# A change to a kernel

A Trainium2 kernel in Tile. Each change is traced through the code before it is run; then its result is given, and at the end why.

## The inputs

From the reference program:

~~~python
kernel_name = 'mk_adaln_d1_jaxref_r8_268de6'
~~~

The reference program's inputs, by name, type and shape:

~~~text
L0_attn_x: float32 [4, 512, 128]
L0_attn_norm_w: float32 [128]
L0_attn_in_w: float32 [512, 128]
L0_attn_in_b: float32 [512]
L0_attn_dwa_k: float32 [256, 1, 4]
L0_attn_dwa_b: float32 [256]
L0_attn_A: float32 [256, 16]
L0_attn_Bm: float32 [16, 256]
L0_attn_sym_k: float32 [256, 1, 9]
L0_attn_sym_b: float32 [256]
L0_attn_pw_w: float32 [256, 256]
L0_attn_pw_b: float32 [256]
L0_attn_ha_w: float32 [128, 256]
L0_attn_ha_b: float32 [128]
L0_attn_hb_w: float32 [128, 256]
L0_attn_hb_b: float32 [128]
L0_attn_fuse_w: float32 [256, 256]
L0_attn_fuse_b: float32 [256]
L0_attn_out_w: float32 [128, 256]
L0_attn_out_b: float32 [128]
L0_ffn_router_w: float32 [160, 128]
L0_ffn_expert_bias: float32 [160]
L0_ffn_w_gate: float32 [160, 64, 128]
L0_ffn_w_down: float32 [160, 128, 64]
L0_ffn_w_gate_shared: float32 [64, 128]
L0_ffn_w_down_shared: float32 [128, 64]
L0_c: float32 [4, 128]
L0_wmod: float32 [128, 768]
~~~

## The kernel

This version passes the check below.

~~~python
from contextlib import ExitStack
import concourse.bass as bass
import concourse.tile as tile
from concourse import mybir
from concourse._compat import with_exitstack
from concourse.bass import ds, ts
from concourse.masks import make_identity
F32 = mybir.dt.float32
BF16 = mybir.dt.bfloat16
AF = mybir.ActivationFunctionType
ALU = mybir.AluOpType
AX = mybir.AxisListType
PSUM = bass.MemoryType.PSUM
P = 128
B, L, D = 4, 512, 128
DI, DS, DC = 256, 16, 4
KS = 2 * DC + 1
PAD = KS // 2
E, INTER, TOPK = 160, 64, 8
ROUTED_SCALE = 2.5
NBLK = E * INTER // P
NW = 8
BPW = NBLK // NW
NCH, ECH = 4, E // 4
JCH = ECH // 2
NT = L // P
VECS = {}
MATS = {}
def _columns(table, widths):
    at = 0
    for name, n in widths:
        table[name] = slice(at, at + n)
        at += n
    return at
NVEC = _columns(
    VECS,
    [
        ("cT", B), ("norm_w", 1), ("in_b", 4), ("dwa_k", 2 * DC), ("dwa_b", 2), ("sym_k", 2 * KS),
        ("sym_b", 2), ("pw_b", 2), ("ha_b", 1), ("hb_b", 1), ("fuse_b", 2), ("out_b", 1),
    ],
)
NMAT = _columns(
    MATS,
    [
        ("in_wT", 2 * DI), ("A", 2 * DS), ("BmT", 2 * DS), ("pw_w", 2 * DI), ("ha_wT", DI),
        ("hb_wT", DI), ("fuse_wT", 2 * DI), ("out_wT", 2 * D), ("router_wT", E), ("w_gsT", INTER),
    ],
)
@with_exitstack
def adaln_block(ctx: ExitStack, tc: tile.TileContext, xT, vecs, wmod, mats, ebias, w_gT, w_dT, w_dsT, outT):
    nc = tc.nc
    const = ctx.enter_context(tc.tile_pool(name="const", bufs=1))
    work = ctx.enter_context(tc.tile_pool(name="work", bufs=2))
    moe = ctx.enter_context(tc.tile_pool(name="moe", bufs=3))
    ps_a = ctx.enter_context(tc.tile_pool(name="ps_a", bufs=2, space=PSUM))
    ps_h = ctx.enter_context(tc.tile_pool(name="ps_h", bufs=2, space=PSUM))
    ps_b = ctx.enter_context(tc.tile_pool(name="ps_b", bufs=2, space=PSUM))
    ps_o = ctx.enter_context(tc.tile_pool(name="ps_o", bufs=2, space=PSUM))
    vec = const.tile([P, NVEC], F32, name="vec")
    nc.sync.dma_start(vec, vecs)
    x_sb = []
    for b in range(B):
        t = const.tile([P, L], F32, tag=f"x{b}", name=f"x{b}")
        x_sb.append(t)
    nc.sync.dma_start(x_sb[0], xT[:, ts(0, L)])
    wmod_sb = const.tile([P, 6 * D], F32, name="wmod_sb")
    nc.scalar.dma_start(wmod_sb, wmod)
    mat = const.tile([P, NMAT], F32, name="mat")
    nc.sync.dma_start(mat, mats)
    eb = const.tile([P, E], F32, name="eb")
    nc.scalar.dma_start(eb, ebias.partition_broadcast(P))
    wds = const.tile([INTER, D], F32, name="wds")
    nc.scalar.dma_start(wds, w_dsT)
    wg_sb, wd_sb = [], []
    for i in range(NW):
        wg = const.tile([P, BPW * P], F32, tag=f"wg{i}", name=f"wg{i}")
        nc.sync.dma_start(wg, w_gT[:, ts(i, BPW * P)])
        wg_sb.append(wg)
        wd = const.tile([P, BPW, D], F32, tag=f"wd{i}", name=f"wd{i}")
        nc.sync.dma_start(wd, w_dT[:, ds(i * BPW, BPW), :])
        wd_sb.append(wd)
        if i < B - 1:
            nc.sync.dma_start(x_sb[i + 1], xT[:, ts(i + 1, L)])
    def v(name, i=0):
        at = VECS[name].start + i
        return vec[:, at : at + 1]
    def m(name):
        return mat[:, MATS[name]]
    ident = const.tile([P, P], F32, name="ident")
    make_identity(nc, ident)
    ident16 = const.tile([P, P], BF16, name="ident16")
    nc.vector.tensor_copy(ident16, ident)
    ones = const.tile([P, P], F32, name="ones")
    nc.vector.memset(ones, 1.0)
    mean = const.tile([P, P], F32, name="mean")
    nc.vector.memset(mean, 1.0 / D)
    eps_ln = const.tile([P, 1], F32, name="eps_ln")
    nc.vector.memset(eps_ln, 1e-5)
    eps_rms = const.tile([P, 1], F32, name="eps_rms")
    nc.vector.memset(eps_rms, 1e-6)
    sel = const.tile([3 * ECH, JCH, P], BF16, name="sel")
    nc.gpsimd.memset(sel, 0.0)
    sel4 = sel.rearrange("p j (e r) -> p j e r", e=2)
    for part in range(3):
        nc.gpsimd.affine_select(
            out=sel4, in_=sel4, compare_op=ALU.not_equal, fill=1.0, base=-part * ECH,
            pattern=[[-2, JCH], [-1, 2], [0, INTER]], channel_multiplier=1,
        )
    vals = []
    for i in range(2):
        t = const.tile([P, 2, L + 2 * PAD], F32, tag=f"vals{i}", name=f"vals{i}")
        nc.vector.memset(t[:, :, 0:PAD], 0.0)
        nc.vector.memset(t[:, :, PAD + L :], 0.0)
        vals.append(t)
    silu_c = const.tile([P, B], F32, name="silu_c")
    nc.scalar.activation(silu_c, vec[:, VECS["cT"]], AF.Silu)
    pm = ps_a.tile([P, 512], F32, tag="a", name="pm")
    for k in range(6):
        nc.tensor.matmul(pm[:, ts(k, B)], wmod_sb[:, ts(k, D)], silu_c, start=True, stop=True)
    mod = const.tile([P, 6, B], F32, name="mod")
    nc.vector.tensor_copy(mod.rearrange("p k b -> p (k b)"), pm[:, : 6 * B])
    for k in (1, 4):
        nc.vector.tensor_scalar_add(mod[:, k, :], mod[:, k, :], 1.0)
    for k in (2, 5):
        g = mod[:, k, :]
        sign = work.tile([P, B], F32, tag="sign", name=f"sign{k}")
        nc.vector.tensor_scalar(sign, g, 0.0, 2.0, ALU.is_ge, ALU.mult)
        size = work.tile([P, B], F32, tag="size", name=f"size{k}")
        nc.vector.tensor_scalar_mul(size, g, -1.0)
        nc.vector.tensor_max(size, size, g)
        nc.vector.tensor_scalar_max(size, size, 0.25)
        nc.vector.scalar_tensor_tensor(g, sign, -1.0, size, ALU.add, ALU.mult)
    BmT = m("BmT").rearrange("p (c s) -> p c s", c=2)
    A = m("A").rearrange("p (c s) -> p c s", c=2)
    pw_w = m("pw_w").rearrange("p (c d) -> p c d", c=2)
    ha_wT = m("ha_wT").rearrange("p (c f) -> p c f", c=2)
    hb_wT = m("hb_wT").rearrange("p (c f) -> p c f", c=2)
    fuse_wT = m("fuse_wT").rearrange("p (c o) -> p c o", c=2)
    out_wT = m("out_wT").rearrange("p (c o) -> p c o", c=2)
    in_wT = m("in_wT")
    pf = ps_a.tile([P, 512], F32, tag="a", name="pf")
    for c in range(2):
        nc.tensor.matmul(pf[:, 0:DS], ha_wT[:, c, :], BmT[:, c, :], start=(c == 0), stop=(c == 1))
    g1 = const.tile([P, DS], F32, name="g1")
    nc.vector.tensor_copy(g1, pf[:, 0:DS])
    pf = ps_a.tile([P, 512], F32, tag="a", name="pf2")
    for c in range(2):
        nc.tensor.matmul(pf[:, 0:DI], hb_wT[:, c, :], pw_w[:, c, :], start=(c == 0), stop=(c == 1))
    hpw = const.tile([P, DI], F32, name="hpw")
    nc.vector.tensor_copy(hpw, pf[:, 0:DI])
    pf = ps_a.tile([P, 512], F32, tag="a", name="pf3")
    for c in range(2):
        nc.tensor.matmul(pf[:, 0:1], hb_wT[:, c, :], v("pw_b", c), start=(c == 0), stop=(c == 1))
    bias_b = const.tile([P, 1], F32, name="bias_b")
    nc.vector.tensor_add(bias_b, pf[:, 0:1], v("hb_b"))
    pf = ps_a.tile([P, 512], F32, tag="a", name="pf4")
    nc.tensor.matmul(pf[0:DS, 0:DI], g1, fuse_wT[:, 0, :], start=True, stop=True)
    w_low = const.tile([DS, DI], F32, name="w_low")
    nc.vector.tensor_copy(w_low, pf[0:DS, 0:DI])
    w_sym = const.tile([P, 2, DI], F32, name="w_sym")
    bias_y = const.tile([P, 2], F32, name="bias_y")
    for c in range(2):
        pf = ps_a.tile([P, 512], F32, tag="a", name=f"pf5_{c}")
        nc.tensor.matmul(pf[:, 0:DI], hpw[:, ts(c, P)], fuse_wT[:, 1, :], start=True, stop=True)
        nc.vector.tensor_copy(w_sym[:, c, :], pf[:, 0:DI])
    for c in range(2):
        pf = ps_a.tile([P, 512], F32, tag="a", name=f"pf6_{c}")
        nc.tensor.matmul(pf[:, 0:1], fuse_wT[:, 0, ts(c, P)], v("ha_b"), start=True, stop=False)
        nc.tensor.matmul(pf[:, 0:1], fuse_wT[:, 1, ts(c, P)], bias_b, start=False, stop=True)
        nc.vector.tensor_add(bias_y[:, c : c + 1], pf[:, 0:1], v("fuse_b", c))
    def rsqrt_mean(sq, eps, name):
        stat = ps_a.tile([P, 512], F32, tag="a", name=f"stat_{name}")
        for c in range(NT):
            nc.tensor.matmul(stat[:, c : c + 1], sq[:, ts(c, P)], mean[:, 0:1], start=True, stop=True)
        rs = work.tile([P, NT], F32, tag="rs", name=f"rs_{name}")
        nc.scalar.activation(rs, stat[:, 0:NT], AF.Sqrt, bias=eps)
        nc.vector.reciprocal(rs, rs)
        diag = work.tile([P, NT, P], F32, tag="diag", name=f"diag_{name}")
        nc.vector.tensor_mul(
            diag,
            ident.unsqueeze(1).to_broadcast([P, NT, P]),
            rs.unsqueeze(2).to_broadcast([P, NT, P]),
        )
        bc = ps_a.tile([P, 512], F32, tag="a", name=f"rsbc_{name}")
        nc.tensor.matmul(bc, ones, diag.rearrange("p c t -> p (c t)"), start=True, stop=True)
        return bc
    def modulated_norm(x, scale, shift, out, name):
        mu = ps_a.tile([P, 512], F32, tag="a", name=f"mu_{name}")
        nc.tensor.matmul(mu, mean, x, start=True, stop=True)
        xc = work.tile([P, L], F32, tag="xc", name=f"xc_{name}")
        nc.vector.tensor_sub(xc, x, mu)
        sq = work.tile([P, L], F32, tag="sq", name=f"sq_{name}")
        nc.scalar.activation(sq, xc, AF.Square)
        yield
        bc = rsqrt_mean(sq, eps_ln, name)
        yield
        nc.vector.tensor_mul(xc, xc, bc)
        nc.scalar.activation(out, xc, AF.Identity, bias=shift, scale=scale)
        yield
    ready = {}
    def mixer_and_router(b):
        x = x_sb[b]
        def md(k):
            return mod[:, k, b : b + 1]
        h = work.tile([P, L], F32, tag="h", name=f"h{b}")
        yield from modulated_norm(x, md(1), md(0), h, f"a{b}")
        sq = work.tile([P, L], F32, tag="sq", name=f"sqh{b}")
        nc.scalar.activation(sq, h, AF.Square)
        yield
        bc = rsqrt_mean(sq, eps_rms, f"r{b}")
        yield
        hn = work.tile([P, L], F32, tag="hn", name=f"hn{b}")
        nc.vector.scalar_tensor_tensor(hn, h, v("norm_w"), bc, ALU.mult, ALU.mult)
        yield
        val = vals[b % 2]
        gate = work.tile([P, 2, L], F32, tag="gate", name=f"gate{b}")
        for o in (2, 3, 0, 1):
            ph = ps_a.tile([P, 512], F32, tag="a", name=f"ph{b}_{o}")
            nc.tensor.matmul(ph, in_wT[:, ts(o, P)], hn, start=True, stop=True)
            if o < 2:
                nc.scalar.activation(gate[:, o, :], ph, AF.Sigmoid, bias=v("in_b", o))
            else:
                nc.scalar.activation(val[:, o - 2, PAD : PAD + L], ph, AF.Identity, bias=v("in_b", o))
            if o % 2:
                yield
        def conv(out, c, kernel, taps, bias, at):
            nc.vector.tensor_scalar(
                out, val[:, c, at : at + L], v(kernel, c * taps), v(bias, c), ALU.mult, ALU.add
            )
            for k in range(1, taps):
                nc.vector.scalar_tensor_tensor(
                    out, val[:, c, at + k : at + k + L], v(kernel, c * taps + k), out, ALU.mult, ALU.add
                )
                if k % 3 == 0:
                    yield
        a = work.tile([P, 2, L], F32, tag="a", name=f"a{b}", bufs=1)
        for c in range(2):
            yield from conv(a[:, c, :], c, "dwa_k", DC, "dwa_b", PAD - 1)
        s = work.tile([P, 2, L], F32, tag="s", name=f"s{b}", bufs=1)
        for c in range(2):
            yield from conv(s[:, c, :], c, "sym_k", KS, "sym_b", 0)
            nc.scalar.activation(s[:, c, :], s[:, c, :], AF.Silu)
        plow = ps_a.tile([P, 512], F32, tag="a", name=f"plow{b}")
        for c in range(2):
            nc.tensor.matmul(plow[0:DS, :], A[:, c, :], a[:, c, :], start=(c == 0), stop=(c == 1))
        low = work.tile([DS, L], F32, tag="low", name=f"low{b}", bufs=1)
        nc.scalar.copy(low, plow[0:DS, :])
        yield
        y = work.tile([P, 2, L], F32, tag="y", name=f"y{b}", bufs=1)
        for o in range(2):
            py = ps_a.tile([P, 512], F32, tag="a", name=f"py{b}_{o}")
            for c in range(2):
                nc.tensor.matmul(py, w_sym[:, c, ts(o, P)], s[:, c, :], start=(c == 0), stop=False)
            nc.tensor.matmul(py, w_low[:, ts(o, P)], low, start=False, stop=True)
            nc.vector.scalar_tensor_tensor(
                y[:, o, :], py, bias_y[:, o : o + 1], gate[:, o, :], ALU.add, ALU.mult
            )
            yield
        po = ps_a.tile([P, 512], F32, tag="a", name=f"po{b}")
        for c in range(2):
            nc.tensor.matmul(po, out_wT[:, c, :], y[:, c, :], start=(c == 0), stop=(c == 1))
        nc.vector.scalar_tensor_tensor(h, po, v("out_b"), h, ALU.add, ALU.add)
        x1 = work.tile([P, L], F32, tag="x1", name=f"x1_{b}")
        nc.vector.scalar_tensor_tensor(x1, h, md(2), x, ALU.mult, ALU.add)
        yield
        h2 = work.tile([P, L], F32, tag="h2", name=f"h2_{b}")
        yield from modulated_norm(x1, md(4), md(3), h2, f"f{b}")
        prob = work.tile([P, NT, E], F32, tag="prob", name=f"prob{b}", bufs=1)
        for half in range(2):
            pl = ps_a.tile([P, 512], F32, tag="a", name=f"pl{b}_{half}")
            for i in range(2):
                t = 2 * half + i
                nc.tensor.matmul(pl[:, ts(i, E)], h2[:, ts(t, P)], m("router_wT"), start=True, stop=True)
            nc.vector.tensor_add(
                prob[:, ds(2 * half, 2), :],
                pl[:, 0 : 2 * E].rearrange("p (i e) -> p i e", i=2),
                eb.unsqueeze(1).to_broadcast([P, 2, E]),
            )
        nc.scalar.activation(prob, prob, AF.Sigmoid)
        yield
        top = work.tile([P, NT, TOPK], F32, tag="top", name=f"top{b}", bufs=1)
        comb = work.tile([P, NT, E], F32, tag="comb", name=f"comb{b}", bufs=1)
        for t in range(NT):
            nc.vector.max(out=top[:, t, :], in_=prob[:, t, :])
            nc.vector.match_replace(
                out=comb[:, t, :], in_to_replace=top[:, t, :], in_values=prob[:, t, :], imm_value=0.0
            )
            if t % 2:
                yield
        nc.vector.tensor_sub(comb, prob, comb)
        tot = work.tile([P, NT], F32, tag="tot", name=f"tot{b}")
        nc.vector.tensor_reduce(tot, top, AX.X, ALU.add)
        nc.vector.tensor_scalar_add(tot, tot, 1e-9)
        nc.vector.reciprocal(tot, tot)
        nc.vector.tensor_scalar_mul(tot, tot, ROUTED_SCALE)
        nc.vector.tensor_mul(comb, comb, tot.unsqueeze(2).to_broadcast([P, NT, E]))
        yield
        parts = work.tile([P, NT, NCH, 3, ECH], BF16, tag="parts", name=f"parts{b}", bufs=1)
        comb4 = comb.rearrange("p t (c e) -> p t c e", c=NCH)
        for part in range(3):
            nc.vector.tensor_copy(parts[:, :, :, part, :], comb4)
            if part < 2:
                nc.vector.tensor_sub(comb4, comb4, parts[:, :, :, part, :])
            yield
        combT = work.tile([3 * ECH, NCH, L], BF16, tag="combT", name=f"combT{b}")
        for c in range(NCH):
            pt = ps_a.tile([P, L], BF16, tag="a", name=f"pt{b}_{c}")
            for t in range(NT):
                nc.tensor.transpose(
                    pt[0 : 3 * ECH, ts(t, P)],
                    parts[:, t, c, :, :].rearrange("p k e -> p (k e)"),
                    ident16,
                )
            nc.vector.tensor_copy(combT[:, c, :], pt[0 : 3 * ECH, :])
            yield
        ready[b] = (x1, h2, combT)
    def experts(b, beside):
        x1, h2, combT = ready.pop(b)
        acc = ps_o.tile([P, 512], F32, tag="o", name=f"acc{b}")
        pending = []
        ph = ps_h.tile([P, 512], F32, tag="h", name=f"phs{b}")
        nc.tensor.matmul(ph[0:INTER, :], m("w_gsT"), h2, start=True, stop=True)
        hs = moe.tile([P, L], F32, tag="hs", name=f"hss{b}")
        nc.scalar.activation(hs[0:INTER, :], ph[0:INTER, :], AF.Silu)
        pending.append((wds, hs[0:INTER, :]))
        n = 0
        def down():
            nonlocal n
            w, hw = pending.pop(0)
            nc.tensor.matmul(acc, w, hw, start=(n == 0), stop=(n == NBLK))
            n += 1
        for j in range(NBLK):
            i, k = divmod(j, BPW)
            ph = ps_h.tile([P, 512], F32, tag="h", name=f"ph1_{b}_{j}")
            nc.tensor.matmul(ph, wg_sb[i][:, ts(k, P)], h2, start=True, stop=True)
            pb = ps_b.tile([P, 512], F32, tag="b", name=f"pb{b}_{j}")
            nc.tensor.matmul(pb, sel[:, j % JCH, :], combT[:, j // JCH, :], start=True, stop=True)
            hs = moe.tile([P, L], F32, tag="hs", name=f"hs{b}_{j}")
            nc.scalar.activation(hs, ph, AF.Silu)
            hw = moe.tile([P, L], F32, tag="hw", name=f"hw{b}_{j}", bufs=4)
            nc.vector.tensor_mul(hw, hs, pb)
            pending.append((wd_sb[i][:, k, :], hw))
            if len(pending) > 2:
                down()
            if j % 2:
                next(beside, None)
        while pending:
            down()
        for _ in beside:
            pass
        res = work.tile([P, L], F32, tag="res", name=f"res{b}")
        nc.vector.scalar_tensor_tensor(res, acc, mod[:, 5, b : b + 1], x1, ALU.mult, ALU.add)
        nc.sync.dma_start(outT[:, ts(b, L)], res)
    for _ in mixer_and_router(0):
        pass
    for b in range(B):
        experts(b, mixer_and_router(b + 1) if b + 1 < B else iter(()))
def kernel(**inputs):
    import numpy as np
    import concourse.bacc as bacc
    from concourse.bass_utils import run_bass_kernel_spmd
    a = {k[3:].removeprefix("attn_").removeprefix("ffn_"): np.asarray(v) for k, v in inputs.items()}
    def col(v, n):
        return v.reshape(n, P, -1).transpose(1, 0, 2).reshape(P, -1)
    vec = {
        "cT": a["c"].T, "norm_w": col(a["norm_w"], 1), "in_b": col(a["in_b"], 4),
        "dwa_k": col(a["dwa_k"], 2), "dwa_b": col(a["dwa_b"], 2), "sym_k": col(a["sym_k"], 2),
        "sym_b": col(a["sym_b"], 2), "pw_b": col(a["pw_b"], 2), "ha_b": col(a["ha_b"], 1),
        "hb_b": col(a["hb_b"], 1), "fuse_b": col(a["fuse_b"], 2), "out_b": col(a["out_b"], 1),
    }
    mats = {
        "in_wT": a["in_w"].T, "A": col(a["A"], 2), "BmT": col(a["Bm"].T, 2), "pw_w": col(a["pw_w"], 2),
        "ha_wT": col(a["ha_w"].T, 2), "hb_wT": col(a["hb_w"].T, 2), "fuse_wT": col(a["fuse_w"].T, 2),
        "out_wT": col(a["out_w"].T, 2), "router_wT": a["router_w"].T, "w_gsT": a["w_gate_shared"].T,
    }
    arrays = {
        "xT": a["x"].reshape(B * L, D).T,
        "vecs": np.concatenate([vec[k] for k in VECS], axis=1),
        "wmod": a["wmod"],
        "mats": np.concatenate([mats[k] for k in MATS], axis=1),
        "ebias": a["expert_bias"],
        "w_gT": a["w_gate"].reshape(E * INTER, D).T,
        "w_dT": a["w_down"].transpose(0, 2, 1).reshape(NBLK, P, D).transpose(1, 0, 2),
        "w_dsT": a["w_down_shared"].T,
    }
    arrays = {f"in_{k}": np.ascontiguousarray(v) for k, v in arrays.items()}
    nc = bacc.Bacc("TRN2", target_bir_lowering=False, num_devices=1)
    args = [
        nc.dram_tensor(k, v.shape, mybir.dt.from_np(v.dtype), kind="ExternalInput").ap()
        for k, v in arrays.items()
    ]
    args.append(nc.dram_tensor("outT", (P, B * L), F32, kind="ExternalOutput").ap())
    with tile.TileContext(nc) as tc:
        adaln_block(tc, *args)
    r = run_bass_kernel_spmd(nc, [arrays], core_ids=[0])
    out = np.asarray(r.results[0]["outT"])
    return np.ascontiguousarray(out.T).reshape(B, L, D)
~~~

## The check

Each version is built for the chip and then run in the instruction-level simulator with its race detector on. The run must end, and the outputs must be finite and agree with the reference within bounds. A version can fail by a data race, a semaphore race, a deadlock, NaN or inf, wrong values, a read of memory that it has not written, or a refusal by the build. The simulator fills memory that was never written with NaN and refuses most reads of bytes that still belong to an earlier tile. Tile gives a tile its slot at its first write; tiles of one tag take their slots in the order in which the code first writes them, while other ready work may be reordered; a deadlock over slots is found when the kernel is built.

## Change 1, to the kernel above

~~~diff
--- before.py
+++ after.py
@@ -7,6 +7,8 @@
 from concourse.masks import make_identity
 F32 = mybir.dt.float32
 BF16 = mybir.dt.bfloat16
+I32 = mybir.dt.int32
+U32 = mybir.dt.uint32
 AF = mybir.ActivationFunctionType
 ALU = mybir.AluOpType
 AX = mybir.AxisListType
@@ -18,11 +20,14 @@
 PAD = KS // 2
 E, INTER, TOPK = 160, 64, 8
 ROUTED_SCALE = 2.5
-NBLK = E * INTER // P
-NW = 8
-BPW = NBLK // NW
-NCH, ECH = 4, E // 4
-JCH = ECH // 2
+BLK = 64
+NPAIR = E // 2
+NOV = 64
+GP = 8
+OWN = E * BLK
+ROWS = OWN + NOV * BLK
+NW = 5
+PPW = NPAIR // NW
 NT = L // P
 VECS = {}
 MATS = {}
@@ -42,20 +47,24 @@
 NMAT = _columns(
     MATS,
     [
-        ("in_wT", 2 * DI), ("A", 2 * DS), ("BmT", 2 * DS), ("pw_w", 2 * DI), ("ha_wT", DI),
-        ("hb_wT", DI), ("fuse_wT", 2 * DI), ("out_wT", 2 * D), ("router_wT", E), ("w_gsT", INTER),
+        ("in_wT", 2 * DI), ("A", 2 * DS), ("out_wT", 2 * D), ("router_wT", E), ("w_gsT", INTER),
+        ("BmT", 2 * DS), ("pw_w", 2 * DI), ("ha_wT", DI), ("hb_wT", DI), ("fuse_wT", 2 * DI),
     ],
 )
+NKEEP = MATS["w_gsT"].stop
 @with_exitstack
-def adaln_block(ctx: ExitStack, tc: tile.TileContext, xT, vecs, wmod, mats, ebias, w_gT, w_dT, w_dsT, outT):
+def adaln_block(
+    ctx: ExitStack, tc: tile.TileContext, xT, vecs, wmod, mats, ebias, w_gT, w_dT, w_dsT, w_ov, out_rows
+):
     nc = tc.nc
     const = ctx.enter_context(tc.tile_pool(name="const", bufs=1))
-    work = ctx.enter_context(tc.tile_pool(name="work", bufs=2))
-    moe = ctx.enter_context(tc.tile_pool(name="moe", bufs=3))
+    work = ctx.enter_context(tc.tile_pool(name="work", bufs=1))
+    moe = ctx.enter_context(tc.tile_pool(name="moe", bufs=2))
     ps_a = ctx.enter_context(tc.tile_pool(name="ps_a", bufs=2, space=PSUM))
+    ps_x = ctx.enter_context(tc.tile_pool(name="ps_x", bufs=2, space=PSUM))
     ps_h = ctx.enter_context(tc.tile_pool(name="ps_h", bufs=2, space=PSUM))
-    ps_b = ctx.enter_context(tc.tile_pool(name="ps_b", bufs=2, space=PSUM))
-    ps_o = ctx.enter_context(tc.tile_pool(name="ps_o", bufs=2, space=PSUM))
+    ps_y = ctx.enter_context(tc.tile_pool(name="ps_y", bufs=2, space=PSUM))
+    dram = ctx.enter_context(tc.tile_pool(name="dram", bufs=1, space=bass.MemoryType.DRAM))
     vec = const.tile([P, NVEC], F32, name="vec")
     nc.sync.dma_start(vec, vecs)
     x_sb = []
@@ -63,33 +72,36 @@
         t = const.tile([P, L], F32, tag=f"x{b}", name=f"x{b}")
         x_sb.append(t)
     nc.sync.dma_start(x_sb[0], xT[:, ts(0, L)])
-    wmod_sb = const.tile([P, 6 * D], F32, name="wmod_sb")
+    wmod_sb = moe.tile([P, 6 * D], F32, tag="xg", name="wmod_sb")
     nc.scalar.dma_start(wmod_sb, wmod)
-    mat = const.tile([P, NMAT], F32, name="mat")
-    nc.sync.dma_start(mat, mats)
+    mat0 = moe.tile([P, NMAT - NKEEP], F32, tag="ow", name="mat0", bufs=2)
+    nc.sync.dma_start(mat0, mats[:, ds(NKEEP, NMAT - NKEEP)])
+    mat = const.tile([P, NKEEP], F32, name="mat")
+    nc.sync.dma_start(mat, mats[:, 0:NKEEP])
     eb = const.tile([P, E], F32, name="eb")
     nc.scalar.dma_start(eb, ebias.partition_broadcast(P))
     wds = const.tile([INTER, D], F32, name="wds")
     nc.scalar.dma_start(wds, w_dsT)
+    for b in range(1, B):
+        nc.sync.dma_start(x_sb[b], xT[:, ts(b, L)])
     wg_sb, wd_sb = [], []
     for i in range(NW):
-        wg = const.tile([P, BPW * P], F32, tag=f"wg{i}", name=f"wg{i}")
-        nc.sync.dma_start(wg, w_gT[:, ts(i, BPW * P)])
+        wg = const.tile([P, PPW * P], F32, tag=f"wg{i}", name=f"wg{i}")
+        nc.sync.dma_start(wg, w_gT[:, ts(i, PPW * P)])
         wg_sb.append(wg)
-        wd = const.tile([P, BPW, D], F32, tag=f"wd{i}", name=f"wd{i}")
-        nc.sync.dma_start(wd, w_dT[:, ds(i * BPW, BPW), :])
+        wd = const.tile([P, PPW, D], F32, tag=f"wd{i}", name=f"wd{i}")
+        nc.sync.dma_start(wd, w_dT[:, ds(i * PPW, PPW), :])
         wd_sb.append(wd)
-        if i < B - 1:
-            nc.sync.dma_start(x_sb[i + 1], xT[:, ts(i + 1, L)])
     def v(name, i=0):
         at = VECS[name].start + i
         return vec[:, at : at + 1]
     def m(name):
-        return mat[:, MATS[name]]
+        at = MATS[name]
+        if at.start < NKEEP:
+            return mat[:, at]
+        return mat0[:, at.start - NKEEP : at.stop - NKEEP]
     ident = const.tile([P, P], F32, name="ident")
     make_identity(nc, ident)
-    ident16 = const.tile([P, P], BF16, name="ident16")
-    nc.vector.tensor_copy(ident16, ident)
     ones = const.tile([P, P], F32, name="ones")
     nc.vector.memset(ones, 1.0)
     mean = const.tile([P, P], F32, name="mean")
@@ -98,16 +110,36 @@
     nc.vector.memset(eps_ln, 1e-5)
     eps_rms = const.tile([P, 1], F32, name="eps_rms")
     nc.vector.memset(eps_rms, 1e-6)
-    sel = const.tile([3 * ECH, JCH, P], BF16, name="sel")
-    nc.gpsimd.memset(sel, 0.0)
-    sel4 = sel.rearrange("p j (e r) -> p j e r", e=2)
-    for part in range(3):
-        nc.gpsimd.affine_select(
-            out=sel4, in_=sel4, compare_op=ALU.not_equal, fill=1.0, base=-part * ECH,
-            pattern=[[-2, JCH], [-1, 2], [0, INTER]], channel_multiplier=1,
-        )
+    ones16 = const.tile([P, P], BF16, name="ones16")
+    nc.vector.memset(ones16, 1.0)
+    tri = const.tile([P, P], BF16, name="tri")
+    nc.gpsimd.affine_select(
+        out=tri, in_=ones16, compare_op=ALU.is_gt, fill=0.0, base=0, pattern=[[1, P]], channel_multiplier=-1
+    )
+    i_own = work.tile([P, E], I32, tag="k1", name="i_own")
+    nc.gpsimd.iota(i_own, pattern=[[GP * P, E // 16], [1, GP], [GP * BLK, 2]], base=0, channel_multiplier=0)
+    i_e = work.tile([P, E], I32, tag="k2", name="i_e")
+    nc.gpsimd.iota(i_e, pattern=[[1, E]], base=0, channel_multiplier=0)
+    i_q = const.tile([P, 1], I32, name="i_q")
+    nc.gpsimd.iota(i_q, pattern=[[0, 1]], base=0, channel_multiplier=1)
+    own = const.tile([P, E], F32, name="own")
+    nc.vector.tensor_copy(own, i_own)
+    key_own = const.tile([P, E], F32, name="key_own")
+    nc.vector.tensor_copy(key_own, i_e)
+    nc.vector.scalar_tensor_tensor(key_own, key_own, 65536.0, own, ALU.mult, ALU.add)
+    far = const.tile([P, E], F32, name="far")
+    nc.vector.tensor_scalar(far, own, -1.0, float(OWN - BLK), ALU.mult, ALU.add)
+    iota_q = const.tile([P, 1], F32, name="iota_q")
+    nc.vector.tensor_copy(iota_q, i_q)
+    ones_e = const.tile([P, E], F32, name="ones_e")
+    nc.vector.memset(ones_e, 1.0)
+    hz = []
+    for i in range(2):
+        t = const.tile([P, 4, P], F32, tag=f"hz{i}", name=f"hz{i}")
+        nc.gpsimd.memset(t, 0.0)
+        hz.append(t)
     vals = []
-    for i in range(2):
+    for i in range(1):
         t = const.tile([P, 2, L + 2 * PAD], F32, tag=f"vals{i}", name=f"vals{i}")
         nc.vector.memset(t[:, :, 0:PAD], 0.0)
         nc.vector.memset(t[:, :, PAD + L :], 0.0)
@@ -130,6 +162,16 @@
         nc.vector.tensor_max(size, size, g)
         nc.vector.tensor_scalar_max(size, size, 0.25)
         nc.vector.scalar_tensor_tensor(g, sign, -1.0, size, ALU.add, ALU.mult)
+    diag_b = work.tile([P, B, D], F32, tag="diag", name="diag_b")
+    nc.vector.tensor_mul(
+        diag_b,
+        ident.unsqueeze(1).to_broadcast([P, B, D]),
+        mod[:, 5, :].unsqueeze(2).to_broadcast([P, B, D]),
+    )
+    pm = ps_a.tile([P, 512], F32, tag="a", name="pgb")
+    nc.tensor.matmul(pm, ones, diag_b.rearrange("p b f -> p (b f)"), start=True, stop=True)
+    gb_tok = const.tile([P, B, D], F32, name="gb_tok")
+    nc.vector.tensor_copy(gb_tok.rearrange("p b f -> p (b f)"), pm)
     BmT = m("BmT").rearrange("p (c s) -> p c s", c=2)
     A = m("A").rearrange("p (c s) -> p c s", c=2)
     pw_w = m("pw_w").rearrange("p (c d) -> p c d", c=2)
@@ -146,7 +188,7 @@
     pf = ps_a.tile([P, 512], F32, tag="a", name="pf2")
     for c in range(2):
         nc.tensor.matmul(pf[:, 0:DI], hb_wT[:, c, :], pw_w[:, c, :], start=(c == 0), stop=(c == 1))
-    hpw = const.tile([P, DI], F32, name="hpw")
+    hpw = work.tile([P, DI], F32, name="hpw")
     nc.vector.tensor_copy(hpw, pf[:, 0:DI])
     pf = ps_a.tile([P, 512], F32, tag="a", name="pf3")
     for c in range(2):
@@ -212,7 +254,7 @@
         hn = work.tile([P, L], F32, tag="hn", name=f"hn{b}")
         nc.vector.scalar_tensor_tensor(hn, h, v("norm_w"), bc, ALU.mult, ALU.mult)
         yield
-        val = vals[b % 2]
+        val = vals[0]
         gate = work.tile([P, 2, L], F32, tag="gate", name=f"gate{b}")
         for o in (2, 3, 0, 1):
             ph = ps_a.tile([P, 512], F32, tag="a", name=f"ph{b}_{o}")
@@ -246,7 +288,7 @@
         low = work.tile([DS, L], F32, tag="low", name=f"low{b}", bufs=1)
         nc.scalar.copy(low, plow[0:DS, :])
         yield
-        y = work.tile([P, 2, L], F32, tag="y", name=f"y{b}", bufs=1)
+        y = work.tile([P, 2, L], F32, tag="a", name=f"y{b}", bufs=1)
         for o in range(2):
             py = ps_a.tile([P, 512], F32, tag="a", name=f"py{b}_{o}")
             for c in range(2):
@@ -278,83 +320,199 @@
             )
         nc.scalar.activation(prob, prob, AF.Sigmoid)
         yield
-        top = work.tile([P, NT, TOPK], F32, tag="top", name=f"top{b}", bufs=1)
-        comb = work.tile([P, NT, E], F32, tag="comb", name=f"comb{b}", bufs=1)
+        top = work.tile([P, NT, TOPK], F32, tag="top", name=f"top{b}")
+        idx = work.tile([P, NT, TOPK], U32, tag="idx", name=f"idx{b}")
+        repl = work.tile([P, NT, E], F32, tag="repl", name=f"repl{b}", bufs=1)
         for t in range(NT):
             nc.vector.max(out=top[:, t, :], in_=prob[:, t, :])
             nc.vector.match_replace(
-                out=comb[:, t, :], in_to_replace=top[:, t, :], in_values=prob[:, t, :], imm_value=0.0
+                out=repl[:, t, :], in_to_replace=top[:, t, :], in_values=prob[:, t, :], imm_value=-1.0
             )
-            if t % 2:
-                yield
-        nc.vector.tensor_sub(comb, prob, comb)
+            nc.vector.max_index(out=idx[:, t, :], in_max=top[:, t, :], in_values=prob[:, t, :])
+        chosen = work.tile([P, NT, E], BF16, tag="chosen", name=f"chosen{b}", bufs=1)
+        nc.vector.tensor_scalar(chosen, repl, 0.0, None, ALU.is_lt)
+        pn = ps_a.tile([P, 512], F32, tag="a", name=f"pn{b}")
+        for t in range(NT):
+            nc.tensor.matmul(pn[:, 0:E], ones16, chosen[:, t, :], start=(t == 0), stop=(t == NT - 1))
+        over = work.tile([P, E], I32, tag="over", name=f"over{b}", bufs=1)
+        nc.vector.tensor_scalar(over, pn[:, 0:E], -1.0, 0.0, ALU.add, ALU.max)
+        nc.vector.tensor_single_scalar(over, over, 6, ALU.logical_shift_right)
+        cum = work.tile([P, E], F32, tag="cum", name=f"cum{b}", bufs=1)
+        nc.vector.tensor_tensor_scan(cum, ones_e, over, 0.0, ALU.mult, ALU.add)
+        away = work.tile([P, E], F32, tag="away", name=f"away{b}", bufs=1)
+        nc.vector.tensor_sub(away, cum, over)
+        nc.vector.scalar_tensor_tensor(away, away, float(BLK), far, ALU.mult, ALU.add)
+        junk = work.tile([NOV, E], F32, tag="junk", name=f"junk{b}", bufs=1)
+        eo = work.tile([NOV, 1], F32, tag="eo", name=f"eo{b}", bufs=1)
+        nc.vector.scalar_tensor_tensor(
+            junk, cum[0:NOV, :], iota_q[0:NOV], ones_e[0:NOV, :], ALU.is_le, ALU.mult, accum_out=eo
+        )
+        peo = ps_a.tile([P, 512], F32, tag="a", name=f"peo{b}")
+        nc.tensor.matmul(peo[0:1, 0:NOV], eo, ident[0:NOV, 0:NOV], start=True, stop=True)
+        eo_row = work.tile([1, NOV], I32, tag="eo_row", name=f"eo_row{b}", bufs=2)
+        nc.vector.tensor_scalar_min(eo_row, peo[0:1, 0:NOV], float(E - 1))
+        keys = work.tile([P, NT, TOPK], F32, tag="keys", name=f"keys{b}", bufs=1)
+        for half in range(2):
+            pr = ps_a.tile([P, 512], F32, tag="a", name=f"pr{b}_{half}")
+            for i in range(2):
+                t = 2 * half + i
+                for u in range(t + 1):
+                    nc.tensor.matmul(
+                        pr[:, ts(i, E)], tri if u == t else ones16, chosen[:, u, :],
+                        start=(u == 0), stop=(u == t),
+                    )
+            rank = pr[:, 0 : 2 * E].rearrange("p (i e) -> p i e", i=2)
+            k1 = work.tile([P, 2, E], F32, tag="k1", name=f"k1_{b}_{half}", bufs=1)
+            k2 = work.tile([P, 2, E], F32, tag="k2", name=f"k2_{b}_{half}", bufs=1)
+            def both(ap):
+                return ap.unsqueeze(1).to_broadcast([P, 2, E])
+            nc.vector.scalar_tensor_tensor(k1, rank, 1.0 - GP, both(away), ALU.mult, ALU.add)
+            nc.vector.scalar_tensor_tensor(k1, rank, float(BLK), k1, ALU.is_ge, ALU.mult)
+            nc.vector.scalar_tensor_tensor(k2, rank, float(GP), both(key_own), ALU.mult, ALU.add)
+            nc.vector.tensor_add(k1, k1, k2)
+            nc.vector.scalar_tensor_tensor(k1, repl[:, ds(2 * half, 2), :], 0.0, k1, ALU.is_lt, ALU.mult)
+            for i in range(2):
+                nc.vector.max(out=keys[:, 2 * half + i, :], in_=k1[:, i, :])
+        ikey = work.tile([P, NT, TOPK], I32, tag="ikey", name=f"ikey{b}", bufs=1)
+        nc.vector.tensor_copy(ikey, keys)
+        slot = work.tile([P, NT, TOPK], U32, tag="slot", name=f"slot{b}", bufs=B)
+        nc.vector.tensor_single_scalar(slot, ikey.bitcast(U32), 0xFFFF, ALU.bitwise_and)
+        ek = work.tile([P, NT, TOPK], I32, tag="ek", name=f"ek{b}", bufs=1)
+        nc.vector.tensor_single_scalar(ek, ikey, 16, ALU.logical_shift_right)
+        hit = work.tile([P, NT, TOPK, TOPK], F32, tag="hit", name=f"hit{b}", bufs=1)
+        for t in range(NT):
+            nc.vector.tensor_tensor(
+                hit[:, t, :, :],
+                ek[:, t, :].unsqueeze(2).to_broadcast([P, TOPK, TOPK]),
+                idx[:, t, :].unsqueeze(1).to_broadcast([P, TOPK, TOPK]),
+                ALU.is_equal,
+            )
+            nc.vector.tensor_mul(
+                hit[:, t, :, :], hit[:, t, :, :], top[:, t, :].unsqueeze(1).to_broadcast([P, TOPK, TOPK])
+            )
+        wk = work.tile([P, NT, TOPK], F32, tag="wk", name=f"wk{b}", bufs=B)
+        nc.vector.tensor_reduce(wk, hit, AX.X, ALU.add)
         tot = work.tile([P, NT], F32, tag="tot", name=f"tot{b}")
         nc.vector.tensor_reduce(tot, top, AX.X, ALU.add)
         nc.vector.tensor_scalar_add(tot, tot, 1e-9)
         nc.vector.reciprocal(tot, tot)
         nc.vector.tensor_scalar_mul(tot, tot, ROUTED_SCALE)
-        nc.vector.tensor_mul(comb, comb, tot.unsqueeze(2).to_broadcast([P, NT, E]))
-        yield
-        parts = work.tile([P, NT, NCH, 3, ECH], BF16, tag="parts", name=f"parts{b}", bufs=1)
-        comb4 = comb.rearrange("p t (c e) -> p t c e", c=NCH)
-        for part in range(3):
-            nc.vector.tensor_copy(parts[:, :, :, part, :], comb4)
-            if part < 2:
-                nc.vector.tensor_sub(comb4, comb4, parts[:, :, :, part, :])
-            yield
-        combT = work.tile([3 * ECH, NCH, L], BF16, tag="combT", name=f"combT{b}")
-        for c in range(NCH):
-            pt = ps_a.tile([P, L], BF16, tag="a", name=f"pt{b}_{c}")
-            for t in range(NT):
-                nc.tensor.transpose(
-                    pt[0 : 3 * ECH, ts(t, P)],
-                    parts[:, t, c, :, :].rearrange("p k e -> p (k e)"),
-                    ident16,
-                )
-            nc.vector.tensor_copy(combT[:, c, :], pt[0 : 3 * ECH, :])
-            yield
-        ready[b] = (x1, h2, combT)
-    def experts(b, beside):
-        x1, h2, combT = ready.pop(b)
-        acc = ps_o.tile([P, 512], F32, tag="o", name=f"acc{b}")
-        pending = []
+        nc.vector.tensor_mul(wk, wk, tot.unsqueeze(2).to_broadcast([P, NT, TOPK]))
         ph = ps_h.tile([P, 512], F32, tag="h", name=f"phs{b}")
         nc.tensor.matmul(ph[0:INTER, :], m("w_gsT"), h2, start=True, stop=True)
-        hs = moe.tile([P, L], F32, tag="hs", name=f"hss{b}")
-        nc.scalar.activation(hs[0:INTER, :], ph[0:INTER, :], AF.Silu)
-        pending.append((wds, hs[0:INTER, :]))
-        n = 0
-        def down():
-            nonlocal n
-            w, hw = pending.pop(0)
-            nc.tensor.matmul(acc, w, hw, start=(n == 0), stop=(n == NBLK))
-            n += 1
-        for j in range(NBLK):
-            i, k = divmod(j, BPW)
-            ph = ps_h.tile([P, 512], F32, tag="h", name=f"ph1_{b}_{j}")
-            nc.tensor.matmul(ph, wg_sb[i][:, ts(k, P)], h2, start=True, stop=True)
-            pb = ps_b.tile([P, 512], F32, tag="b", name=f"pb{b}_{j}")
-            nc.tensor.matmul(pb, sel[:, j % JCH, :], combT[:, j // JCH, :], start=True, stop=True)
-            hs = moe.tile([P, L], F32, tag="hs", name=f"hs{b}_{j}")
-            nc.scalar.activation(hs, ph, AF.Silu)
-            hw = moe.tile([P, L], F32, tag="hw", name=f"hw{b}_{j}", bufs=4)
-            nc.vector.tensor_mul(hw, hs, pb)
-            pending.append((wd_sb[i][:, k, :], hw))
-            if len(pending) > 2:
-                down()
-            if j % 2:
-                next(beside, None)
-        while pending:
-            down()
-        for _ in beside:
+        hs = work.tile([INTER, L], F32, tag="sq", name=f"hss{b}")
+        nc.scalar.activation(hs, ph[0:INTER, :], AF.Silu)
+        h2_tok = work.tile([P, NT, D], F32, tag="h2_tok", name=f"h2_tok{b}", bufs=2)
+        base = work.tile([P, NT, D], F32, tag="base", name=f"base{b}", bufs=3)
+        pt = ps_a.tile([P, NT, D], F32, tag="a", name=f"pt{b}")
+        for t in range(NT):
+            nc.tensor.transpose(pt[:, t, :], h2[:, ts(t, P)], ident)
+        nc.vector.tensor_copy(h2_tok, pt)
+        pt = ps_a.tile([P, NT, D], F32, tag="a", name=f"psh{b}")
+        for t in range(NT):
+            nc.tensor.matmul(pt[:, t, :], hs[:, ts(t, P)], wds, start=True, stop=True)
+        nc.vector.tensor_mul(base, pt, gb_tok[:, b, :].unsqueeze(1).to_broadcast([P, NT, D]))
+        pt = ps_a.tile([P, NT, D], F32, tag="a", name=f"px1_{b}")
+        for t in range(NT):
+            nc.tensor.transpose(pt[:, t, :], x1[:, ts(t, P)], ident)
+        nc.vector.tensor_add(base, base, pt)
+        table = dram.tile([ROWS, D], F32, tag=f"table{b}", name=f"table{b}")
+        for t in range(NT):
+            for k in range(TOPK):
+                ins = nc.gpsimd.indirect_dma_start(
+                    out=table, out_offset=bass.IndirectOffsetOnAxis(ap=slot[:, t, k : k + 1], axis=0),
+                    in_=h2_tok[:, t, :], in_offset=None,
+                )
+                ins = ins.ins
+                tc.declare_no_dep(ins, group=f"dispatch{b}", reason="different rows")
+                tc.add_to_no_dep_group(f"dispatch{b}", ins)
+        ready[b] = (table, slot, wk, eo_row, base)
+    nhz = 0
+    def experts(b):
+        nonlocal nhz
+        table, slot, wk, eo_row, base = ready.pop(b)
+        result = dram.tile([ROWS, D], F32, tag=f"result{b}", name=f"result{b}")
+        def rows(t, g):
+            r = t[ds(g * GP * P, GP * P), :]
+            if g < NPAIR // GP:
+                return r.rearrange("(p j) f -> p j f", j=GP)
+            return r.rearrange("(j p) f -> p j f", j=GP)
+        for g in range(ROWS // (GP * P)):
+            xg = moe.tile([P, GP, D], F32, tag="xg", name=f"xg{b}_{g}")
+            nc.sync.dma_start(xg, rows(table, g))
+            yg = moe.tile([P, GP, D], F32, tag="yg", name=f"yg{b}_{g}")
+            spare = g >= NPAIR // GP
+            for half in range(2):
+                if spare:
+                    ow = moe.tile([P, 4, 2, D + INTER], F32, tag="ow", name=f"ow{b}_{g}_{half}")
+                    with tc.manual_schedule(engines={mybir.EngineType.SP}):
+                        for c in range(4):
+                            for r in range(2):
+                                q = (g * GP + half * 4 + c - NPAIR) * 2 + r
+                                e = nc.sync.value_load(eo_row[0:1, q : q + 1], min_val=0, max_val=E - 1)
+                                nc.sync.dma_start(
+                                    ow[:, c, r, :],
+                                    w_ov[ds(e, 1), :, ds(r * D, D + INTER)].rearrange("e p k -> p (e k)"),
+                                )
+                px = ps_x.tile([P, 512], F32, tag="x", name=f"px{b}_{g}_{half}")
+                for c in range(4):
+                    nc.tensor.transpose(px[:, ts(c, P)], xg[:, half * 4 + c, :], ident)
+                xs = moe.tile([P, 4, P], F32, tag="xs", name=f"xs{b}_{g}_{half}")
+                nc.vector.tensor_copy(xs.rearrange("p c r -> p (c r)"), px)
+                ph = ps_h.tile([P, 4, P], F32, tag="h", name=f"ph{b}_{g}_{half}")
+                for c in range(4):
+                    j = g * GP + half * 4 + c
+                    if spare:
+                        w = ow[:, c, :, :].rearrange("p r k -> p (r k)")[:, D : 2 * D]
+                    else:
+                        w = wg_sb[j // PPW][:, ts(j % PPW, P)]
+                    nc.tensor.matmul(ph[:, c, :], w, xs[:, c, :], start=True, stop=True)
+                h = hz[nhz % len(hz)]
+                nhz += 1
+                for r in range(2):
+                    at = ds(r * BLK, BLK)
+                    nc.scalar.activation(h[at, :, at], ph[at, :, at], AF.Silu)
+                if not spare:
+                    py = ps_y.tile([P, 512], F32, tag="y", name=f"py{b}_{g}_{half}")
+                    for c in range(4):
+                        j = g * GP + half * 4 + c
+                        nc.tensor.matmul(
+                            py[:, ts(c, P)], h[:, c, :], wd_sb[j // PPW][:, j % PPW, :], start=True, stop=True
+                        )
+                    nc.vector.tensor_copy(yg[:, ds(half * 4, 4), :].rearrange("p c f -> p (c f)"), py)
+                    continue
+                for r in range(2):
+                    at = ds(r * BLK, BLK)
+                    py = ps_y.tile([P, 512], F32, tag="y", name=f"py{b}_{g}_{half}_{r}")
+                    for c in range(4):
+                        nc.tensor.matmul(
+                            py[at, ts(c, P)], h[at, c, at], ow[at, c, r, ds(r * INTER, D)], start=True, stop=True
+                        )
+                    nc.vector.tensor_copy(
+                        yg[at, ds(half * 4, 4), :].rearrange("p c f -> p (c f)"), py[at, :]
+                    )
+            nc.sync.dma_start(rows(result, g), yg)
+        out_sb = work.tile([P, NT, D], F32, tag="out_sb", name=f"out_sb{b}")
+        for t in range(NT):
+            yk = moe.tile([P, TOPK, D], F32, tag="yk", name=f"yk{b}_{t}", bufs=2)
+            for k in range(TOPK):
+                nc.gpsimd.indirect_dma_start(
+                    out=yk[:, k, :], out_offset=None, in_=result,
+                    in_offset=bass.IndirectOffsetOnAxis(ap=slot[:, t, k : k + 1], axis=0),
+                )
+            acc = out_sb[:, t, :]
+            nc.vector.tensor_scalar_mul(acc, yk[:, 0, :], wk[:, t, 0:1])
+            for k in range(1, TOPK):
+                nc.vector.scalar_tensor_tensor(acc, yk[:, k, :], wk[:, t, k : k + 1], acc, ALU.mult, ALU.add)
+            nc.vector.tensor_mul(acc, acc, gb_tok[:, b, :])
+            nc.vector.tensor_add(acc, acc, base[:, t, :])
+            nc.sync.dma_start(out_rows[ds(b * L + t * P, P), :], acc)
+    for b in range(B):
+        for _ in mixer_and_router(b):
             pass
-        res = work.tile([P, L], F32, tag="res", name=f"res{b}")
-        nc.vector.scalar_tensor_tensor(res, acc, mod[:, 5, b : b + 1], x1, ALU.mult, ALU.add)
-        nc.sync.dma_start(outT[:, ts(b, L)], res)
-    for _ in mixer_and_router(0):
-        pass
-    for b in range(B):
-        experts(b, mixer_and_router(b + 1) if b + 1 < B else iter(()))
+        if b:
+            experts(b - 1)
+    experts(B - 1)
 def kernel(**inputs):
     import numpy as np
     import concourse.bacc as bacc
@@ -373,6 +531,7 @@
         "ha_wT": col(a["ha_w"].T, 2), "hb_wT": col(a["hb_w"].T, 2), "fuse_wT": col(a["fuse_w"].T, 2),
         "out_wT": col(a["out_w"].T, 2), "router_wT": a["router_w"].T, "w_gsT": a["w_gate_shared"].T,
     }
+    w_d2 = np.tile(a["w_down"].transpose(0, 2, 1), (1, 2, 1))
     arrays = {
         "xT": a["x"].reshape(B * L, D).T,
         "vecs": np.concatenate([vec[k] for k in VECS], axis=1),
@@ -380,8 +539,9 @@
         "mats": np.concatenate([mats[k] for k in MATS], axis=1),
         "ebias": a["expert_bias"],
         "w_gT": a["w_gate"].reshape(E * INTER, D).T,
-        "w_dT": a["w_down"].transpose(0, 2, 1).reshape(NBLK, P, D).transpose(1, 0, 2),
+        "w_dT": a["w_down"].transpose(0, 2, 1).reshape(NPAIR, P, D).transpose(1, 0, 2),
         "w_dsT": a["w_down_shared"].T,
+        "w_ov": np.concatenate([w_d2, a["w_gate"].transpose(0, 2, 1), w_d2], axis=2),
     }
     arrays = {f"in_{k}": np.ascontiguousarray(v) for k, v in arrays.items()}
     nc = bacc.Bacc("TRN2", target_bir_lowering=False, num_devices=1)
@@ -389,9 +549,8 @@
         nc.dram_tensor(k, v.shape, mybir.dt.from_np(v.dtype), kind="ExternalInput").ap()
         for k, v in arrays.items()
     ]
-    args.append(nc.dram_tensor("outT", (P, B * L), F32, kind="ExternalOutput").ap())
+    args.append(nc.dram_tensor("out", (B * L, D), F32, kind="ExternalOutput").ap())
     with tile.TileContext(nc) as tc:
         adaln_block(tc, *args)
     r = run_bass_kernel_spmd(nc, [arrays], core_ids=[0])
-    out = np.asarray(r.results[0]["outT"])
-    return np.ascontiguousarray(out.T).reshape(B, L, D)
+    return np.asarray(r.results[0]["out"]).reshape(B, L, D)
~~~

### Trace

1. The diff by hunk.
- Constants: `BLK = 64`, `NPAIR = 80`, `NOV = 64`, `GP = 8`, `OWN = 10240`, `ROWS = 14336`, `NW = 5`, `PPW = 16`.
- `MATS` is reordered and `NKEEP = 1024`, so `mat0` is 1568 columns.
- Pools: `work` goes to bufs 1 and `moe` to bufs 2. PSUM pools are `ps_a`, `ps_x`, `ps_h`, `ps_y`. A DRAM pool is added.
- `wmod_sb` moves to tag `xg` and `mat0` to tag `ow`.
- `sel` and `ident16` are removed. `tri`, the iotas, `own`, `key_own`, `far`, `hz` are added. There is one `vals`.
- `gb_tok` is built through tags `diag` and `a`. `hpw` moves to `work`. `y` moves to tag `a`.
- The router computes ranks, `slot`, `wk`, `eo_row`, `base`, then scatters `h2_tok` into DRAM `table`.
- `experts` loads `table` by group, runs per-pair matmuls, stores `result`, and gathers by `slot`.
- Host: `w_ov` of shape [160, 128, 320] and a token-major output.

2. PSUM. Four pools with two slots of 2 KiB each give 8 banks, which is all of PSUM. `pn`, `peo`, `pr` and `pt` ([P, 4, 128] fp32) each fit one bank. In `pr` the group for i=0 ends before the `start=True` of i=1, so clearing the bits leaves finished data alone.

3. SBUF per partition.
- const: `wg` and `wd` take 10 × 8192 = 81920, x 8192, `mat` 4096, `vals` 4160, `hz` 4096, `gb_tok` 2048, `w_sym` 2048, `w_low` 1024, and the small tiles about 6 KiB. That is about 111 KiB.
- moe: `xg` 8192, `yg` 8192, `ow` 2 × 6272 (`mat0` is larger than 4·2·192·4 = 6144), `xs` 4096, `yk` 8192. That is about 40 KiB.
- work: nine 2 KiB tags including `out_sb` make 18 KiB, with `low` 2 more. `gate`, `a`, `s` take 12, `h2_tok` 4, `base` 6, `prob` and `repl` 5, and the rest about 11. That is about 58 KiB by this rough count.

The rough total of about 209 KiB lies near the limit, so the next step adds it in bytes.

4. The sum in bytes, with `NVEC` = 45.
- const: 180 + 8192 + 4096 + 640 + 512 + 81920 + 1536 (`ident`, `ones`, `mean`) + 512 (`ones16`, `tri`) + 2560 (`own`, `key_own`, `far`, `ones_e`) + 4096 + 4160 + 2048 + 2048 + 1024 + about 500 for the tiny tiles = 114024.
- moe: 8192 + 8192 + 12544 + 4096 + 8192 = 41216.
- work: `h`, `xc`, `sq`, `diag`, `hn`, `x1`, `h2`, `out_sb`, `low` are nine tags in all, 18432, so step 3 counted `low` twice. Add 12288, 4096, 6144, 5120, `k1` and `k2` 2560, `chosen` 1280, `over`/`cum`/`away`/`junk` 2560, `hit` 1024, `hpw` 1024, `eo_row` 512, `slot` and `wk` 1024, `top`/`idx`/`keys`/`ikey`/`ek` 640, and tiny tags about 200. The sum is 56904.

The total is 212144. The Trainium skill, SBUF — State Buffer, gives about 208 KiB usable. It fits by about 700 bytes, and padding could eat that margin. A refusal for space is possible, not certain.

5. Do the shared tags form a slot cycle?
- `y` on tag `a`: the last readers of `a` are the `plow` matmuls, which come before the first write of `y` and do not depend on it.
- `hs` on tag `sq`: the earlier `sq` is released after the `stat` matmuls.
- `mat0` is read only in setup. `m("A")` and `m("out_wT")` now sit in `mat`, and the first `ow` has a second slot.
- `i_own` and `i_e` are consumed in setup.
- `eo_row` (bufs 2) for b=2 needs the slot of b=0, read by `experts(0)`, which the code writes before mixer 2.
- `base` has 3 slots and `slot` has 4.

Every release precedes its waiter in program order.

6. Slot arithmetic. `own` for e = 16g + 2j + r should be 1024g + j + 512r. The iota pattern is `[[1024, 10], [1, 8], [512, 2]]`, which gives exactly that.
- For rank < 64 the row is own + 8·rank. With `(p j)` and p = 64r + rank, row = 8p + j matches.
- For rank ≥ 64: k1 + k2 = away − 7·rank + 8·rank + key_own, with away = 64·(cum − over) − own + 10176. The low part is 10240 + 64·start + (rank − 64), a linear row under `(j p)`.
- The largest key is 159·65536 + 14335, below 2^24, so it is exact in fp32.
- Expert 0 at rank 0 has key 0. It ties with unchosen zeros and still decodes to slot 0, expert 0.
- Spare blocks number the sum of (n−1)>>6, at most 4096/64 = 64, so `NOV` covers them.

The indices agree.

7. Who writes `table` before it is read? The tile is `table = dram.tile([ROWS, D], ...)`, and its only writer is the scatter `out=table, out_offset=...slot[:, t, k : k + 1]`. That is 4 × 8 DMAs of 128 rows, so 4096 rows out of 14336. No memset or zero-fill DMA of `table` appears in the diff. The reader is `nc.sync.dma_start(xg, rows(table, g))` for g = 0..13, whole 1024-row groups.
- g = 0 holds experts 0 to 15, 64 rows each. The mean load per expert is 4096/160 = 25.6, so any expert under 64 tokens leaves rows unwritten.
- Over all 14 groups at least 10240 rows are unwritten whatever the data.

These loads read DRAM that was never written, and the simulator holds NaN there.

8. Where do those rows go? `xg` is transposed by `nc.tensor.transpose(px[:, ts(c, P)], xg[:, half * 4 + c, :], ident)`. Whether the simulator's transpose spreads NaN across rows, the Trainium skill does not say. If it only moves data, the NaN columns pass into `xs`, `ph`, `h[at, :, at]` and `py`. In `py` the NaN column of `h[:, c, :]` is an output row, so only unused rows of `result` carry NaN, and the gather by `slot` skips them. The output could then be finite, but NaN still runs through TensorE and the Silu, and the unwritten read has already occurred. The check lists that read as a failure.

9. Remaining places.
- The 32 scatters write distinct rows under `declare_no_dep`. The ranks are unique per expert through `tri` and `ones16`.
- `hz` is zeroed, and only its diagonal blocks are rewritten.
- The r = 0 and r = 1 row tiles get separate `py` tiles.
- The gate slice `[:, D : 2 * D]` of the 384 columns is the last 64 of r = 0 and the first 64 of r = 1, both gate weights.
- Several new forms could meet a builder check: `tensor_tensor_scan` with an int32 input, `is_equal` on I32 against U32, 64 `value_load` registers per batch, and `manual_schedule`. Their definitions are left out, so nothing is concluded from them.

10. Weighing. A build refusal would come first, but it is only possible: the space margin is under 1 KiB and the new forms are undecided. The load of unwritten `table` rows is certain on every schedule and comes ahead of any NaN in an engine. The forecast is a failure by reading never-written memory at `nc.sync.dma_start(xg, rows(table, g))`, with NaN on the way as the next most likely report.

Verdict before the run: it reads memory that it has not written, or goes out of bounds (chance of passing: 10 in 100).

### Result

The version produced NaN or inf.

~~~text
NonfiniteError: table0_475 has 74880 nan elements, 57.12890625%
~~~

## Trying a fix

Step 7 found this fault. `table0_475` is batch 0's `table`; 74880 elements at 57.12890625% imply a read of 131072, one 1024-row group of 128 columns, with 585 rows unwritten. Every table needs a full zero fill ordered before its scatters.

~~~diff
--- before.py
+++ after.py
@@ -139,4 +139,12 @@
         nc.gpsimd.memset(t, 0.0)
         hz.append(t)
+    tables = []
+    for b in range(B):
+        table = dram.tile([ROWS, D], F32, tag=f"table{b}", name=f"table{b}")
+        for i in range(ROWS // (4 * P)):
+            nc.sync.dma_start(
+                table[ds(i * 4 * P, 4 * P), :].rearrange("(p j) f -> p j f", j=4), hz[i % 2]
+            )
+        tables.append(table)
     vals = []
     for i in range(1):
@@ -417,5 +425,5 @@
             nc.tensor.transpose(pt[:, t, :], x1[:, ts(t, P)], ident)
         nc.vector.tensor_add(base, base, pt)
-        table = dram.tile([ROWS, D], F32, tag=f"table{b}", name=f"table{b}")
+        table = tables[b]
         for t in range(NT):
             for k in range(TOPK):
~~~

Each table gets 28 fills of 512 rows, exactly 14336, from `hz` while it is still all zero; Tile orders the later Silu writes after those reads. The fills lie outside the dispatch group, so the scatters should wait for them. No SBUF is added. Unused rows then give zero through the Silu. The main risks are the ordering of many DMAs on one DRAM tile and a fault in later, so far unreached gathers. Chance of passing: 77 in 100.

The patched version passed the check.

The run confirms the repair: all four tables, 28 fills of 512 rows each, are finite before their scatters; it was not run on a chip. The patch cures the fault, keeps the whole change and adds no SBUF. The try said that every table needs a full zero fill; strictly, only the rows that the scatters miss must be written, and the value must be finite, not necessarily zero, but which rows those are depends on the data. The patch adds orders: 112 fills go onto the SP queue, the scatters of a table wait for its 28, and the first Silu into each `hz` tile waits for the fills read from it. `result` needs no fill, since the groups store all its rows.

## Why change 1 failed

The deciding rule comes from the check: unwritten memory holds NaN, and a block load needs all its rows written, even those that no later index names. Before the change there was no such table; each expert block took all tokens of `h2`, and `combT` weighted them.

Harm on a chip is unsettled (not run). The matmuls keep each unused row apart, but the Trainium skill, TensorE: Matmul & The Clock Gate, writes a transpose as the data times the identity, so whether a leftover NaN would spread across rows is left open.

The trace in hindsight. The forecast was right about the failure and its place, but not about the kind reported: the verdict named a read of unwritten memory, and the result is NaN, which step 10 held to be only the next most likely report. Step 7 decided it. The report came as NaN in `table0_475` itself, so the path through `px`, `ph` and `py` in step 8 was never seen with NaN in it. Step 4 is false at "`NVEC` = 45": the widths add to 46, so `vec` takes 184 bytes and the total is 212148. The space doubt of step 4 is settled, since the version was built. The forms that step 9 left open on unprinted definitions stand unchanged in the patched version, which passed. No second fault showed.

To carry over. When a change writes only some rows of a new tile, as a scatter by index does, and later loads it in whole blocks, count the rows written against the rows read, and find the write that covers the difference before the load that reads them.
